# A change to a kernel

A Trainium2 kernel in raw Bass. Each change is traced through the code before it is run; then its result is given, and at the end why.

## The inputs

The reference program's inputs, by name, type and shape:

~~~text
x: float32 [625, 256]
src: int32 [20000]
dst: int32 [20000]
L0_gnn_W_l: float32 [256, 256]
L0_gnn_W_r: float32 [256, 256]
L0_gnn_b_r: float32 [256]
L0_mix_Wqkv: float32 [768, 256]
L0_mix_bqkv: float32 [768]
L0_mix_Wproj: float32 [256, 256]
L0_mix_bproj: float32 [256]
L0_mix_temperature: float32 [1, 8, 1, 1]
L0_ffn_W1: float32 [256, 1024]
L0_ffn_b1: float32 [1024]
L0_ffn_Wg: float32 [1024, 8]
L0_ffn_bg: float32 [8]
L0_ffn_Wd: float32 [8, 1024, 256]
L0_ffn_bd: float32 [8, 256]
~~~

## The kernel

This version passes the check below. Parts that the changes do not touch are left out, as marked.

~~~python
from contextlib import ExitStack
import concourse.bass as bass
from concourse import mybir
F32 = mybir.dt.float32
F16 = mybir.dt.float16
BF16 = mybir.dt.bfloat16
I32 = mybir.dt.int32
U32 = mybir.dt.uint32
ALU = mybir.AluOpType
ACT = mybir.ActivationFunctionType
AX = mybir.AxisListType
P = 128
LN_EPS = 1e-5
NORM_EPS = 1e-12
def gps_layer(nc, x, edges, w_qkv, b_qk, b_v, w_lr, b_r, w_proj, b_proj, temp,
              w1, b1, wg, bg, wd, bd, rows_sorted, out):
    N, C = out.shape
    TP = 125
    T = N // TP
    KC = C // P
    NCH = edges.shape[2]
    GC = 5
    NG = NCH // GC
    OHB = 7
    OHW = TP * (T - 1) + P
    H = temp.shape[1]
    D = C // H
    HG = P // D
    SC2 = float(D) ** 0.5
    SC = SC2 ** 0.5
    HID = w1.shape[2]
    KH = HID // P
    E = bg.shape[1]
    HALF = [(0, (N + 1) // 2), ((N + 1) // 2, N)]
    HW = HALF[0][1]
    BANK = 512
    SPLIT = [(0, BANK), (BANK, N)]
    EB = 4
    EVEN = 112
    assert (T + E - 1) % EB == 0 and EB <= T
    assert N == T * TP and NG * GC == NCH and H == 2 * HG
    with ExitStack() as ctx:
        def sb(name, shape, dt=F32):
            return ctx.enter_context(nc.sbuf_tensor(name, shape, dt))
        def sem(name):
            return ctx.enter_context(nc.semaphore(name))
        ps = ctx.enter_context(nc.psum_tensor("ps", [P, 8, BANK], F32))
        psf = ps[:, :, :].rearrange("p b n -> p (b n)")
        x_all = sb("x_all", [P, T, C])
        x_sb = x_all[0:TP]
        edges_sb = sb("edges_sb", [P, 2, NCH], I32)
        src_i, dst_i = edges_sb[0:TP, 0], edges_sb[0:TP, 1]
# ... lines 53 to 68 left out
        WD = E * KH * C
        OH = OHB * 2 * GC * OHW // 2
        BIG = 2 * KH * N
        assert OH + 6 * N <= WD + BIG and T * (N + 1) <= WD
        mem = sb("mem", [P, WD + BIG])
        wd_sb = mem[:, 0:WD].rearrange("p (e k c) -> p e k c", e=E, k=KH)
        big = mem[:, WD:WD + BIG]
        bd_sb = sb("bd_sb", [E, C])
        ident = sb("ident", [P, P])
# ... lines 78 to 80 left out
        ones_c = sb("ones_c", [P, P])
# ... lines 82 to 100 left out
        QB = P + 1
# ... lines 102 to 106 left out
        hT = big[:, 0:KH * N].rearrange("p (k n) -> p k n", k=KH)
        hT_step = big[:, KH * N:KH * N + EB * KH * TP].rearrange("p (b k n) -> p b k n", b=EB, k=KH)
# ... lines 109 to 112 left out
        RW = C + rows_sorted.shape[1]
        row = sb("row", [TP, T, RW])
        RK = rows_sorted.shape[1]
        x2n = row[:, :, 0:C]
        kept = row[:, :, C:C + RK]
        x2 = kept[:, :, 0:C]
        selp = kept[:, :, C:C + E]
# ... lines 120 to 132 left out
        MA = sb("MA", [P, 2, P])
        ks = sb("ks", [P, 2])
        vs = sb("vs", [P, 2])
        NGB = 4
# ... lines 137 to 140 left out
        PW = N + N % 2
        lgT = yT_sb[:, 0:N]
        selT = yT_sb[0:E, N:2 * N]
        perm = at_sb[0:TP, 0:T * PW // 2].bitcast(BF16).rearrange("p (t n) -> p t n", t=T)
        xs = qk_sb[0:TP, 0:3 * T * C // 2].bitcast(BF16).rearrange("p (i t c) -> p i t c", i=3, t=T)
        A = at_sb[0:TP, :].rearrange("p (t n) -> p t n", t=T)
        AT = big[0:TP, 0:T * N].rearrange("p (s n) -> p s n", s=T)
# ... lines 148 to 153 left out
        se = sb("se", [TP, T])
        eq = sb("eq", [TP, T, E])
        rk = sb("rk", [TP, T])
        tri = sb("tri", [TP, TP])
        tot = sb("tot", [TP, E, T])
# ... lines 159 to 163 left out
        STEPS = T + E - 1
# ... lines 165 to 171 left out
        stair = sb("stair", [1, 4, STEPS], I32)
# ... lines 173 to 181 left out
        in_bd = sem("in_bd")
# ... lines 183 to 242 left out
        x2_ready = sem("x2_ready")
        f_ps = sem("f_ps")
        h_ready = sem("h_ready")
        lg_ps = sem("lg_ps")
        ex_in = sem("ex_in")
        ex_ready = sem("ex_ready")
        rank_in = sem("rank_in")
        rank_ps = sem("rank_ps")
        pos_ready = sem("pos_ready")
        rows_sent = sem("rows_sent")
        rows_back = sem("rows_back")
        stair_ready = sem("stair_ready")
        hT_staged = sem("hT_staged")
        selT_ps = sem("selT_ps")
        selT_ready = sem("selT_ready")
        bd_ps = sem("bd_ps")
        acc_ready = sem("acc_ready")
        e_ps = sem("e_ps")
        out_sent = sem("out_sent")
        AW = TP + 1
        TW = (T - 1) * TP
        def a_last(t):
            return ps[:, 5 + t // 4, P * (t % 4):P * (t % 4) + AW]
        def sum_parts():
            for t in range(T):
                yield cum[:, t, 0:TW + 1], ps[0:TP, t, 0:TW + 1]
            yield cum[:, 0:4, TW + 1:N + 1], ps[0:TP, 5, :].rearrange("p (t n) -> p t n", n=P)[:, :, 1:AW]
            yield cum[:, 4, TW + 1:N + 1], ps[0:TP, 6, 1:AW]
        def at_block(s, t):
            return ps[0:TP, s, TP * t:TP * (t + 1)] if t < 4 else ps[0:TP, 5 + s // 4, TP * (s % 4):TP * (s % 4 + 1)]
        def at_parts():
            for s in range(T):
                yield AT[:, s, 0:TW], ps[0:TP, s, 0:TW]
            yield AT[:, 0:4, TW:N], ps[0:TP, 5, 0:TW].rearrange("p (s n) -> p s n", n=TP)
            yield AT[:, 4, TW:N], ps[0:TP, 6, 0:TP]
        def act_steps(g):
            return 5 if g == 0 else 4 if g % 3 == 1 else 3
        QKV_BANKS = (7, 4, 5, 6)
        JOB_M = 0
        JOB_QKT = JOB_M + 1
        JOB_U = JOB_QKT + T
        JOB_N = JOB_U + 4
        JOBS = JOB_N + 4
        FIRST = 3
        halves = [(hg, hf) for hg in range(2) for hf in range(2)]
        def groups_past(job):
            return [g for g in (OHB + 2 * job - 1, OHB + 2 * job) if OHB <= g < NG]
        def x_bank(j):
            return ps[:, 4 + j, :]
        def wide(b):
            return psf[:, BANK * b:BANK * b + T * P].rearrange("p (t n) -> p t n", n=P)[:, :, 0:TP]
        def x2T_bank(t):
            return ps[:, 4 + t % 4, 0:KC * TP].rearrange("p (c n) -> p c n", c=KC)
        RP_BANKS = ((0, 7), (2, 1))
        def tiles(row):
            return row.rearrange("p (t n) -> p t n", n=TP)
        units = [(hg, hf, m, pr) for hg in range(2) for hf in range(2) for m in range(T) for pr in range(2)]
        SLOTS = 3
        block = ctx.enter_context(nc.Block())
        @block.sync
        def _(sp):
            sp.dma_start(edges_sb[:, :, :], edges).then_inc(in_e, 16)
            sp.wait_ge(in_x, 16)
            sp.dma_start(wqkv_sb[:, :, :], w_qkv).then_inc(in_wqkv, 16)
            sp.dma_start(bqk_all[:, :], b_qk.partition_broadcast(P)).then_inc(in_bqk, 16)
            sp.dma_start(wlr_sb[:, :, :], w_lr).then_inc(in_wlr, 16)
            sp.dma_start(br_all[:, :], b_r.partition_broadcast(P)).then_inc(in_bias, 16)
            sp.dma_start(bproj_all[:, :], b_proj.partition_broadcast(P)).then_inc(in_bias, 16)
            sp.dma_start(temp_all[:, :], temp.partition_broadcast(P)).then_inc(in_bias, 16)
            sp.dma_start(bv_sb[:, :], b_v).then_inc(in_bv, 16)
            sp.dma_start(wproj_sb[:, :, :], w_proj).then_inc(in_wproj, 16)
            sp.dma_start(w1_sb[:, :, :], w1).then_inc(in_w1, 16)
            sp.dma_start(b1_sb[:, :], b1).then_inc(in_gate, 16)
            sp.wait_ge(wg_zero, 1)
            sp.dma_start(wg_sb[:, :, 0:E], wg).then_inc(in_gate, 16)
            sp.dma_start(bg_all[:, :], bg.partition_broadcast(P)).then_inc(in_gate, 16)
            sp.dma_start(bd_sb[:, :], bd).then_inc(in_bd, 16)
            sp.wait_ge(A_ready, T)
            for e in range(E):
                sp.dma_start(wd_sb[:, e, :, :], wd[:, e, :, :]).then_inc(in_wd, 16)
            sp.wait_ge(rows_sent, 16 * T)
            by_row = rows_sorted.rearrange("(t p) c -> p t c", p=TP)
            sp.dma_start(kept[0:EVEN], by_row[0:EVEN]).then_inc(rows_back, 16)
            sp.dma_start(kept[EVEN:TP], by_row[EVEN:TP]).then_inc(rows_back, 16)
        @block.gpsimd
        def _(pool):
            made = [0]
            def step(ins):
                made[0] += 1
                ins.then_inc(pool_chain, 1)
                pool.wait_ge(pool_chain, made[0])
            nc.gpsimd.memset(zeros[:, :], 0.0).then_inc(zeros_ready, 1)
            step(nc.gpsimd.iota(node_ids[:, :], pattern=[[1, OHW]], base=0, channel_multiplier=0,
                                allow_small_or_imprecise_dtypes=True))
            step(nc.gpsimd.iota(ids_m1[:, :], pattern=[[1, OHW]], base=-1, channel_multiplier=0,
                                allow_small_or_imprecise_dtypes=True))
            nc.gpsimd.iota(thr[:, :], pattern=[[TP, T + 1]], base=0, channel_multiplier=0,
                           allow_small_or_imprecise_dtypes=True).then_inc(ids_ready, 1)
            step(nc.gpsimd.memset(ident[:, :], 0.0))
            nc.gpsimd.affine_select(out=ident[:, :], in_=ident[:, :], compare_op=ALU.not_equal, fill=1.0,
                                    base=0, pattern=[[-1, P]], channel_multiplier=1).then_inc(ident_ready, 1)
            step(nc.gpsimd.memset(ones_c[:, :], 1.0))
            nc.gpsimd.iota(erank[:, :], pattern=[[-1, E]], base=E, channel_multiplier=0,
                           allow_small_or_imprecise_dtypes=True).then_inc(ranks_ready, 1)
            step(nc.gpsimd.memset(base_col[:, :], 2.0 * N * SC2 * SC2))
            step(nc.gpsimd.memset(qk[:, :, 2:4, P:QB], 1.0))
            step(nc.gpsimd.iota(step_m[:, :], pattern=[[1, STEPS]], base=-E, channel_multiplier=0,
                                allow_small_or_imprecise_dtypes=True))
            b4 = blk[:, :].rearrange("p (j d) -> p j d", d=D)
            step(nc.gpsimd.memset(blk[:, :], 1.0))
            step(nc.gpsimd.affine_select(out=b4, in_=b4, compare_op=ALU.is_ge, fill=0.0,
                                         base=0, pattern=[[-D, HG], [0, D]], channel_multiplier=1))
            step(nc.gpsimd.affine_select(out=b4, in_=b4, compare_op=ALU.is_ge, fill=0.0,
                                         base=D - 1, pattern=[[D, HG], [0, D]], channel_multiplier=-1))
            step(nc.gpsimd.memset(tri[:, :], 1.0))
            step(nc.gpsimd.affine_select(out=tri[:, :], in_=tri[:, :], compare_op=ALU.is_gt, fill=0.0,
                                         base=0, pattern=[[1, TP]], channel_multiplier=-1))
            nc.gpsimd.memset(z[:, :, C:C + 1], 1.0).then_inc(consts_ready, 1)
            pool.wait_ge(A_done, 1)
            pool.wait_ge(in_bias, 48)
            step(nc.gpsimd.tensor_tensor(br_sb[:, :], br_sb[:, :], bproj_sb[:, :], ALU.add))
            for t in range(T):
                ins = nc.gpsimd.tensor_tensor(xb[:, t, :], x_sb[:, t, :], br_sb[:, :], ALU.add)
            ins.then_inc(xb_ready, 1)
            nc.gpsimd.iota(node, pattern=[[TP, T]], base=0, channel_multiplier=1,
                           allow_small_or_imprecise_dtypes=True).then_inc(node_ready, 1)
            pool.wait_ge(node_ready, 1)
            pool.wait_ge(pos_ready, 1)
            for t in range(T):
                nc.gpsimd.indirect_dma_start(rows_sorted, bass.IndirectOffsetOnAxis(pos[:, t:t + 1], 0),
                                             kept[:, t, :], None).then_inc(rows_sent, 16)
            for t in range(T):
                pool.wait_ge(acc_ready, T + E + t)
                nc.gpsimd.indirect_dma_start(out, bass.IndirectOffsetOnAxis(node_u[:, t:t + 1], 0),
                                             x2[:, t, :], None).then_inc(out_sent, 16)
            pool.wait_ge(out_sent, 16 * T)
        @block.scalar
        def _(act):
            act.dma_start(x_all[:, :, :], x).then_inc(in_x, 16)
            act.wait_ge(root_ready, 1)
            nc.scalar.activation(root[:, :], root[:, :], ACT.Sqrt)
            def step_rows(g, first, last):
                for j in range(first, last):
                    ins = nc.scalar.activation(oh[:, g % OHB, 0, j, :], ids_m1[:, :], ACT.Sign,
                                               bias=half_src[:, g * GC + j:g * GC + j + 1])
                return ins
            def fill(g):
                if g >= OHB:
                    act.wait_ge(oh_free, g - OHB + 1)
                step_rows(g, 0, act_steps(g)).then_inc(steps_ready, 1)
            def fill_past(job):
                for g in groups_past(job):
                    fill(g)
            def square(t):
                act.wait_ge(qk_ready, t + 1)
                nc.scalar.activation(sq[:, t, :].rearrange("p (b c) -> p b c", b=4), qk[:, t, :, 0:P], ACT.Square
                                     ).then_inc(sq_ready, 1)
            act.wait_ge(ids_ready, 1)
            act.wait_ge(half_ready, 1)
            step_rows(0, 0, 3)
            act.wait_ge(var_ready, 1)
            nc.scalar.activation(rstd[:, :], rstd[:, :], ACT.Sqrt).then_inc(std_ready, 1)
            step_rows(0, 3, act_steps(0)).then_inc(steps_ready, 1)
            for j in range(3):
                own = slice(2 * TP * j, min(2 * TP * (j + 1), N))
                act.wait_ge(xT_ps, j + 1)
                nc.scalar.copy(xnT[:, :, own], x_bank(j)[:, 0:KC * (own.stop - own.start)].rearrange(
                    "p (c n) -> p c n", c=KC)).then_inc(xT_copied, 1)
# ... lines 411 to 413 left out
            for t in range(T):
                act.wait_ge(qkv_ps, T + t + 1)
                nc.scalar.copy(vz[:, t, 0:2 * C], ps[0:TP, QKV_BANKS[(T + t) % 4], :]).then_inc(vz_ready, 1)
                if t == 0:
                    act.wait_ge(sums_ready, 1)
                    nc.scalar.activation(nrm[:, :, 0, :], nrm[:, :, 0, :], ACT.Sqrt, scale=SC2)
                    nc.scalar.activation(nrm[:, :, 1, :], nrm[:, :, 1, :], ACT.Sqrt).then_inc(std_ready, 1)
# ... lines 421 to 423 left out
            for j in range(T):
                act.wait_ge(b7_full, JOB_QKT + j + 1)
                nc.scalar.copy(qkT[:, 4 * TP * j:4 * TP * (j + 1)], ps[:, 7, 0:4 * TP]).then_inc(b7_free, 1)
                fill_past(JOB_QKT + j)
            for j in range(4):
                fill_past(JOB_U + j)
            act.wait_ge(consts_ready, 1)
            for j, (hg, hf) in enumerate(halves):
                lo, hi = HALF[hf]
                act.wait_ge(b7_full, JOB_N + j + 1)
                nc.scalar.activation(rn[:, hg, lo:hi], ps[:, 7, 0:hi - lo], ACT.Identity, bias=base_col[:, :]
                                     ).then_inc(b7_free, 1)
                fill_past(JOB_N + j)
            act.wait_ge(A_done, 1)
            for n, (sums, banks) in enumerate(sum_parts()):
                if n % 2 == 0:
                    nc.scalar.copy(sums, banks).then_inc(A_copied_a, 1)
            for u, (hg, hf, m, pr) in enumerate(units):
                lo, hi = HALF[hf]
                w = hi - lo
                act.wait_ge(s_ps, u // 2 + 1)
                if u >= NGB:
                    act.wait_ge(g_used, (u - NGB) // 2 + 1)
                b = 2 * (u % SLOTS)
                nc.scalar.activation(gsq[:, u % NGB, :, 0:w], ps[0:TP, b:b + 2, 0:w], ACT.Square,
                                     bias=sc2_col[0:TP, :]).then_inc(g_ready, 1)
            for t in range(T):
                act.wait_ge(var2_ready, t + 1)
                nc.scalar.activation(rstd[:, t:t + 1], rstd[:, t:t + 1], ACT.Sqrt).then_inc(std2_ready, 1)
            for t in range(T):
                act.wait_ge(x2T_ps, t + 1)
                nc.scalar.copy(x2nT[:, :, TP * t:TP * (t + 1)], x2T_bank(t)).then_inc(x2T_ready, 1)
            act.wait_ge(in_gate, 48)
            def hidden(again):
                for k in range(KH):
                    act.wait_ge(f_ps, again * KH + k + 1)
                    nc.scalar.activation(hT[:, k, :], psf[:, 1024 * (k % 2):1024 * (k % 2) + N], ACT.Gelu,
                                         bias=b1_sb[:, k:k + 1]).then_inc(h_ready, 1)
            hidden(0)
            act.wait_ge(ex_in, 1)
            nc.scalar.activation(ex[:, :, :], lg[:, :, :], ACT.Exp).then_inc(ex_ready, 1)
            for c in range(KC):
                act.wait_ge(xsT_ps, c + 1)
                nc.scalar.copy(x2nT[:, c, :], psf[:, 1024 * c:1024 * c + N]).then_inc(xsT_ready, 1)
            hidden(1)
            act.wait_ge(stair_ready, 1)
            act.wait_ge(h_ready, 2 * KH)
            with act.Fori(0, STEPS // EB) as i:
                for b in range(EB):
                    first = act.value_load(stair[0:1, 1, bass.ds(i * EB + b, 1)], max_val=(T - 1) * TP)
                    act.wait_ge(e_ps, i * EB + (b + 1))
                    nc.scalar.copy(hT_step[:, b, :, :], hT[:, :, bass.ds(first, TP)]).then_inc(hT_staged, 1)
        @block.vector
        def _(dve):
            made = [0]
            def step(ins):
                made[0] += 1
                ins.then_inc(dve_chain, 1)
                dve.wait_ge(dve_chain, made[0])
            nc.vector.memset(root[:, :], 1.0).then_inc(root_ready, 1)
            step(nc.vector.memset(sc2_col[:, :], SC2))
            nc.vector.memset(wg_sb[:, :, :], 0.0).then_inc(wg_zero, 1)
            dve.wait_ge(in_e, 16)
            nc.vector.tensor_copy(src_f[:, :], src_i[:, :])
            step(nc.vector.tensor_copy(dst_f[:, :], dst_i[:, :]))
            nc.vector.tensor_scalar(half_src[:, :], src_f[:, :], -1.0, 0.5, ALU.mult, ALU.add).then_inc(half_ready, 1)
            dve.wait_ge(in_x, 16)
            for t in range(T):
# ... lines 492 to 495 left out
            step(ins)
            nc.vector.tensor_scalar(rstd[:, :], mv[:, :, 1], LN_EPS, None, ALU.add).then_inc(var_ready, 1)
            dve.wait_ge(ids_ready, 1)
            step(nc.vector.tensor_tensor(ge, dst_f[:, None, :].broadcast_to([TP, T + 1, NCH]),
# ... lines 500 to 502 left out
            for t in range(T):
                nc.vector.tensor_scalar(xn[:, t, :], x_sb[:, t, :], mv[:, t, 0:1], rstd[:, t:t + 1],
                                        ALU.subtract, ALU.mult).then_inc(xn_ready, 1)
            step(nc.vector.tensor_tensor(inr, ge[:, 0:T, :], ge[:, 1:T + 1, :], ALU.subtract))
            nc.vector.tensor_reduce(in_tile[:, :, :], inr.rearrange("p k (g j) -> p k g j", j=GC),
                                    AX.X, ALU.add).then_inc(flag_rows, 1)
            def fill(g):
                if g >= OHB:
                    dve.wait_ge(oh_free, g - OHB + 1)
                for j in range(GC):
                    col = g * GC + j
                    ins = nc.vector.tensor_scalar(oh[:, g % OHB, 1, j, :], node_ids[:, :], dst_f[:, col:col + 1], None,
                                                  ALU.is_equal)
                    if j >= act_steps(g):
                        ins = nc.vector.tensor_scalar(oh[:, g % OHB, 0, j, :], ids_m1[:, :], src_f[:, col:col + 1], 2.0,
                                                      ALU.is_ge, ALU.mult)
                ins.then_inc(oh_ready, 1)
            def fill_past(job):
                for g in groups_past(job):
                    fill(g)
            def biased(t):
                dve.wait_ge(qkv_ps, t + 1)
                nc.vector.tensor_tensor(qk[:, t, :, 0:P], ps[0:TP, QKV_BANKS[t % 4], :].rearrange("p (b c) -> p b c", b=4),
                                        bqk_sb[:, :].rearrange("p (b c) -> p b c", b=4), ALU.add).then_inc(qk_ready, 1)
            def head_sums(t):
                dve.wait_ge(sq_ready, t + 1)
                return nc.vector.tensor_reduce(nrm[:, t].rearrange("p w h -> p (w h)"),
                                               sq[:, t, :].rearrange("p (h d) -> p h d", d=D), AX.X, ALU.add)
# ... lines 531 to 539 left out
            nc.vector.tensor_scalar(flag_f[:, :, :], ps[0:1, 0, 0:T * NG].rearrange("p (k g) -> p k g", k=T),
                                    0.0, None, ALU.is_gt).then_inc(flag_read, 1)
            dve.wait_ge(flag_read, 1)
            ranks = erank[0:1, 0:T, None].broadcast_to([1, T, NG])
# ... lines 544 to 556 left out
            step(nc.vector.scalar_tensor_tensor(flag_g[:, :], flag_3[:, :], 128.0, flag_g[:, :], ALU.mult, ALU.add))
            nc.vector.tensor_scalar(flags[:, :], flag_g[:, :], float(E), None, ALU.add).then_inc(flags_ready, 1)
            head_sums(1)
            biased(3)
# ... lines 561 to 569 left out
            nc.vector.scalar_tensor_tensor(nrm[:, :, 0, :], nrm[:, :, 0, :], SC2,
                                           temp_sb[:, None, :].broadcast_to([TP, T, H]), ALU.mult, ALU.mult)
            nc.vector.tensor_scalar(nrm[:, :, 1, :], nrm[:, :, 1, :], SC, None, ALU.mult).then_inc(norms_ready, 1)
            dve.wait_ge(norms_ready, 1)
            for t in range(T):
# ... lines 575 to 590 left out
            for j, (hg, hf) in enumerate(halves):
                lo, hi = HALF[hf]
                dve.wait_ge(b7_full, JOB_U + j + 1)
                nc.vector.scalar_tensor_tensor(uq[:, hg, lo:hi], ps[:, 7, 0:hi - lo], ks[:, hg:hg + 1],
                                               qT[:, hg, lo:hi], ALU.add, ALU.mult).then_inc(b7_free, 1)
                fill_past(JOB_U + j)
            for j in range(4):
# ... lines 598 to 610 left out
            for k in range(4):
                hg, (lo, hi) = k // 2, HALF[k % 2]
                dve.wait_ge(g_used, T * (k + 1))
                nc.vector.scalar_tensor_tensor(yT[:, hg, lo:hi], ps[:, 6 + k % 2, 0:hi - lo], vs[:, hg:hg + 1],
                                               rn[:, hg, lo:hi], ALU.add, ALU.mult).then_inc(y_left, 1)
                dve.wait_ge(y_left, k + 1)
                nc.vector.tensor_scalar(yT[:, hg, lo:hi], yT[:, hg, lo:hi], bv_sb[:, hg:hg + 1], None, ALU.add
# ... lines 618 to 620 left out
            for n, (counts, blocks) in enumerate(at_parts()):
                dve.wait_ge(AT_ps, min(n + 1, T))
                nc.vector.tensor_copy(counts, blocks).then_inc(AT_copied, 1)
            dve.wait_ge(xb_ready, 1)
            for t in range(T + 1):
                if t < T:
# ... lines 627 to 630 left out
                    step(nc.vector.scalar_tensor_tensor(x2[:, t, :], a[:, 0:C], cnt[:, t:t + 1], xb[:, t, :],
                                                        ALU.mult, ALU.add))
                    nc.vector.tensor_tensor(x2[:, t, :], x2[:, t, :], rest[:, 0:C], ALU.add).then_inc(x2_ready, 1)
                    dve.wait_ge(x2_ready, t + 1)
                    step(nc.vector.bn_stats(bn[:, t, :], x2[:, t, :]))
# ... lines 636 to 638 left out
                if t >= 1:
                    dve.wait_ge(std2_ready, t)
                    step(nc.vector.reciprocal(rstd[:, t - 1:t], rstd[:, t - 1:t]))
                    nc.vector.tensor_scalar(x2n[:, t - 1, :], x2[:, t - 1, :], mv[:, t - 1, 0:1], rstd[:, t - 1:t],
                                            ALU.subtract, ALU.mult).then_inc(xn2_ready, 1)
            dve.wait_ge(xn2_ready, T)
            step(nc.vector.tensor_copy(xs[:, 0], x2n))
# ... lines 646 to 657 left out
            step(nc.vector.tensor_reduce(mx[:, :], lg[:, :, :], AX.X, ALU.max))
            mxb = mx[:, :, None].broadcast_to([TP, T, E])
            nc.vector.tensor_tensor(lg[:, :, :], lg[:, :, :], mxb, ALU.subtract).then_inc(ex_in, 1)
            dve.wait_ge(ex_in, 1)
            step(nc.vector.scalar_tensor_tensor(eq[:, :, :], lg[:, :, :], 0.0,
                                                erank[:, None, :].broadcast_to([TP, T, E]),
                                                ALU.is_equal, ALU.mult))
            step(nc.vector.tensor_reduce(rk[:, :], eq[:, :, :], AX.X, ALU.max))
            nc.vector.tensor_tensor(eq[:, :, :], eq[:, :, :], rk[:, :, None].broadcast_to([TP, T, E]),
                                    ALU.is_equal).then_inc(rank_in, 1)
            dve.wait_ge(rank_in, 1)
            dve.wait_ge(ex_ready, 1)
            step(nc.vector.tensor_reduce(se[:, :], ex[:, :, :], AX.X, ALU.add))
            step(nc.vector.reciprocal(se[:, :], se[:, :]))
            nc.vector.tensor_tensor(selp, eq[:, :, :], se[:, :, None].broadcast_to([TP, T, E]), ALU.mult)
            dve.wait_ge(rank_ps, 1)
            pre = ps[0:TP, 5, 0:T * E].rearrange("p (t e) -> p e t", e=E)
            step(nc.vector.tensor_copy(tot[:, :, :], ps[0:TP, 6, 0:T * E].rearrange("p (t e) -> p e t", e=E)))
            flat = [a[:, :, :].rearrange("p e t -> p (e t)") for a in (tot, inc)]
            step(nc.vector.tensor_tensor_scan(flat[1], ones_c[0:TP, 0:T * E], flat[0], 0.0, ALU.mult, ALU.add))
            step(nc.vector.tensor_tensor(at_e[:, :, :], inc[:, :, :], tot[:, :, :], ALU.subtract))
            step(nc.vector.tensor_tensor(at_e[:, :, :], at_e[:, :, :], pre, ALU.add))
            step(nc.vector.tensor_tensor(at_e[:, :, :], at_e[:, :, :], eq[:, :, :].rearrange("p t e -> p e t"),
                                         ALU.mult))
            step(nc.vector.tensor_reduce(pos_f[:, :], at_e[:, :, :].rearrange("p e t -> p t e"), AX.X, ALU.add))
            nc.vector.tensor_copy(pos[:, :], pos_f[:, :]).then_inc(pos_ready, 1)
            for t in range(T):
                nc.vector.tensor_scalar(perm[:, t, :], node_ids[:, 0:PW], pos_f[:, t:t + 1], None, ALU.is_equal
                                        ).then_inc(perm_ready, 1)
            step(nc.vector.tensor_tensor(past[:, :, :], inc[0:1, 0:E - 1, T - 1:T].broadcast_to([1, E - 1, T - 1]),
                                         thr[0:1, None, 1:T].broadcast_to([1, E - 1, T - 1]), ALU.is_gt))
            step(nc.vector.tensor_reduce(end_at[:, :], past[:, :, :], AX.X, ALU.add))
            step(nc.vector.tensor_tensor(end_at[:, :], end_at[:, :], erank[0:1, 0:E - 1], ALU.subtract))
            step(nc.vector.tensor_tensor(ended[:, :, :], step_m[:, :, None].broadcast_to([1, STEPS, E - 1]),
                                         end_at[:, None, :].broadcast_to([1, STEPS, E - 1]), ALU.is_gt))
            step(nc.vector.tensor_reduce(stair_e[:, :], ended[:, :, :], AX.X, ALU.add))
            step(nc.vector.scalar_tensor_tensor(stair_t[:, :], step_m[:, :], float(E), stair_e[:, :],
                                                ALU.add, ALU.subtract))
            nc.vector.tensor_copy(stair_f[:, 0, :], stair_e[:, :])
            nc.vector.tensor_scalar(stair_f[:, 1, :], stair_t[:, :], float(TP), None, ALU.mult)
            step(nc.vector.tensor_scalar(stair_f[:, 2, :], stair_t[:, :], float(RW), float(C), ALU.mult, ALU.add))
            step(nc.vector.scalar_tensor_tensor(stair_f[:, 3, :], stair_f[:, 2, :], float(C), stair_e[:, :],
                                                ALU.add, ALU.add))
            nc.vector.tensor_copy(stair[:, :, :], stair_f[:, :, :]).then_inc(stair_ready, 1)
            dve.wait_ge(rows_back, 32)
            nc.vector.tensor_copy(node_u[:, :], node)
            dve.wait_ge(selT_ps, 1)
            nc.vector.tensor_copy(tiles(selT), wide(5)[0:E]).then_inc(selT_ready, 1)
            for t in range(T):
                dve.wait_ge(bd_ps, t + 1)
                nc.vector.tensor_tensor(x2[:, t, :], x2[:, t, :], ps[0:TP, t, 0:C], ALU.add
                                        ).then_inc(acc_ready, 1)
            rows_flat = row[:, :, :].rearrange("p t c -> p (t c)")
            dve.wait_ge(stair_ready, 1)
            with dve.Fori(0, STEPS // EB) as i:
                for b in range(EB):
                    at_row = dve.value_load(stair[0:1, 2, bass.ds(i * EB + b, 1)], max_val=(T - 1) * RW + C)
                    at_prob = dve.value_load(stair[0:1, 3, bass.ds(i * EB + b, 1)], max_val=T * RW - 1)
                    tile_x2 = rows_flat[:, bass.ds(at_row, C)]
                    dve.wait_ge(e_ps, i * EB + (EB + b + 1))
                    dve.wait_ge(acc_ready, i * EB + (T + b))
                    nc.vector.scalar_tensor_tensor(tile_x2, ps[0:TP, b, 0:C], rows_flat[:, bass.ds(at_prob, 1)],
                                                   tile_x2, ALU.mult, ALU.add).then_inc(acc_ready, 1)
        @block.tensor
        def _(pe):
            mm = nc.tensor.matmul
            def zeroed(b):
                mm(ps[:, b, :], zeros[:, 0:P], zeros[:, :], start=True, stop=False, skip_group_check=True)
            pe.wait_ge(zeros_ready, 1)
            for n in range(18):
                zeroed(1 + n % 3)
            pe.wait_ge(ident_ready, 1)
            for j in range(3):
                first, last = 2 * j, min(2 * j + 2, T)
                pe.wait_ge(xn_ready, last)
                for c in range(KC):
                    for t in range(first, last):
                        at = TP * (c * (last - first) + t - first)
                        ins = nc.tensor.transpose(x_bank(j)[:, at:at + TP], xn[:, t, P * c:P * (c + 1)],
                                                  ident[0:TP, 0:TP])
                ins.then_inc(xT_ps, 1)
            def projected(n, t, parts):
                for lo, hi, w in parts:
                    for c in range(KC):
                        ins = mm(ps[0:TP, QKV_BANKS[n % 4], lo:hi], xnT[:, c, TP * t:TP * (t + 1)], w[:, c, :],
                                 start=(c == 0), stop=(c == KC - 1))
                ins.then_inc(qkv_ps, 1)
            pe.wait_ge(in_wqkv, 16)
            for t in range(T):
                pe.wait_ge(xT_copied, min(t // 2 + 1, 3))
                if 1 <= t < 4:
                    pe.wait_ge(xT_copied, t)
# ... lines 750 to 752 left out
                if t == 1:
                    pe.wait_ge(flag_rows, 1)
                    pe.wait_ge(ranks_ready, 1)
                    mm(ps[0:1, 0, 0:T * NG], ones_c[0:TP, 0:1], in_tile[:, :, :].rearrange("p k g -> p (k g)"),
                       start=True, stop=True).then_inc(flag_sum, 1)
            pe.wait_ge(in_wlr, 16)
            for t in range(T):
# ... lines 760 to 770 left out
            def group(g):
# ... lines 772 to 802 left out
                mm(ps[:, 6, 256:258], zeros[:, 0:P], zeros[:, 0:2], start=False, stop=False,
                   skip_group_check=True).then_inc(oh_free, 1)
            def groups_to(job):
                for g in range(FIRST + 2 * job, min(FIRST + 2 * job + 2, NG)):
                    group(g)
            def sums():
                for hg in range(2):
                    for t in range(T):
                        mm(ps[:, 7, QB * hg:QB * (hg + 1)], qk[:, t, 2 + hg, 0:P], qk[:, t, 2 + hg, :],
                           start=(t == 0), stop=(t == T - 1))
                for hg in range(2):
                    for t in range(T):
                        ins = mm(ps[:, 7, 2 * QB + hg:2 * QB + hg + 1], v[:, t, P * hg:P * (hg + 1)],
                                 ones_c[0:TP, 0:1], start=(t == 0), stop=(t == T - 1))
                ins.then_inc(b7_full, 1)
            def transposed_qk(j):
                for n in range(4 * j, 4 * j + 4):
                    part, t = n // T, n % T
                    ins = nc.tensor.transpose(ps[:, 7, TP * (n % 4):TP * (n % 4 + 1)],
                                              qk[:, t, part, 0:P], ident[0:TP, 0:TP])
                ins.then_inc(b7_full, 1)
# ... lines 824 to 833 left out
            for j, (hg, hf) in enumerate(halves):
                lo, hi = HALF[hf]
                pe.wait_ge(b7_free, JOB_U + j)
                mm(ps[:, 7, 0:hi - lo], MA[:, hg, :], qT[:, hg, lo:hi], start=True, stop=True).then_inc(b7_full, 1)
                groups_to(JOB_U + j)
            for j, (hg, hf) in enumerate(halves):
                lo, hi = HALF[hf]
                pe.wait_ge(b7_free, JOB_N + j)
                mm(ps[:, 7, 0:hi - lo], blk[:, :], uq[:, hg, lo:hi], start=True, stop=True).then_inc(b7_full, 1)
                groups_to(JOB_N + j)
            for g in range(FIRST + 2 * JOBS, NG):
# ... lines 845 to 912 left out
            for t in range(T):
                pe.wait_ge(xn2_ready, t + 1)
                if t >= 4:
                    pe.wait_ge(x2T_ready, t - 3)
                for c in range(KC):
                    ins = nc.tensor.transpose(x2T_bank(t)[:, c], x2n[:, t, P * c:P * (c + 1)], ident[0:TP, 0:TP])
                ins.then_inc(x2T_ps, 1)
            def hidden(again):
                for k in range(KH):
                    if k >= 2:
                        pe.wait_ge(h_ready, again * KH + k - 1)
                    if not again and k == KH // 2 + 2:
                        gate(0)
                    if again and k == KH - 1:
                        pe.wait_ge(rows_back, 32)
                        for t in range(T):
                            ins = nc.tensor.transpose(wide(5)[0:E, t, :], selp[:, t, :], ident[0:TP, 0:TP])
                        ins.then_inc(selT_ps, 1)
                    for lo, hi in SPLIT:
                        for c in range(KC):
                            ins = mm(psf[:, 1024 * (k % 2) + lo:1024 * (k % 2) + hi],
                                     w1_sb[:, c, P * k:P * (k + 1)], x2nT[:, c, lo:hi],
                                     start=(c == 0), stop=(c == KC - 1))
                    ins.then_inc(f_ps, 1)
            def gate(half):
                pe.wait_ge(h_ready, 4 * (half + 1))
                for lo, hi in SPLIT:
                    for i in range(4):
                        k = 4 * half + i
                        ins = mm(psf[D * i:D * (i + 1), 4 * BANK + lo:4 * BANK + hi], wg_sb[:, k, :], hT[:, k, lo:hi],
                                 start=(half == 0), stop=(half == 1), tile_position=(0, D * i),
                                 skip_group_check=True)
                if half:
                    ins.then_inc(lgT_ps, 1)
            pe.wait_ge(in_w1, 16)
            pe.wait_ge(in_gate, 48)
            pe.wait_ge(x2T_ready, T)
            hidden(0)
            gate(1)
            pe.wait_ge(lgT_copied, 1)
            for t in range(T):
                ins = mm(ps[0:TP, 4, E * t:E * (t + 1)], lgT[:, TP * t:TP * (t + 1)], part_sum[:, :],
                         start=True, stop=True)
            ins.then_inc(lg_ps, 1)
            pe.wait_ge(rank_in, 1)
            sel = eq[:, :, :].rearrange("p t e -> p (t e)")
            mm(ps[0:TP, 5, 0:T * E], tri[:, :], sel, start=True, stop=True)
            mm(ps[0:TP, 6, 0:T * E], ones_c[0:TP, 0:TP], sel, start=True, stop=True).then_inc(rank_ps, 1)
            pe.wait_ge(xs_ready, 1)
            pe.wait_ge(perm_ready, T)
            for c in range(KC):
                for lo, hi in SPLIT:
                    for n in range(3 * T):
                        ins = mm(psf[:, 1024 * c + lo:1024 * c + hi], xs[:, n // T, n % T, P * c:P * (c + 1)],
                                 perm[:, n % T, lo:hi], start=(n == 0), stop=(n == 3 * T - 1))
                ins.then_inc(xsT_ps, 1)
            pe.wait_ge(xsT_ready, KC)
            hidden(1)
            pe.wait_ge(h_ready, 2 * KH)
            pe.wait_ge(selT_ready, 1)
            pe.wait_ge(in_bd, 16)
            for t in range(T):
                mm(ps[0:TP, t, 0:C], selT[:, TP * t:TP * (t + 1)], bd_sb[:, :],
                   start=True, stop=True).then_inc(bd_ps, 1)
            pe.wait_ge(in_wd, 16 * E)
            pe.wait_ge(stair_ready, 1)
            pe.sem_inc(e_ps, EB)
            with pe.Fori(0, STEPS // EB) as i:
                for b in range(EB):
                    e = pe.value_load(stair[0:1, 0, bass.ds(i * EB + b, 1)], max_val=E - 1)
                    pe.wait_ge(hT_staged, i * EB + (b + 1))
                    pe.wait_ge(acc_ready, i * EB + (T - EB + b + 1))
                    for k in range(KH):
                        ins = mm(ps[0:TP, b, 0:C], hT_step[:, b, k, :],
                                 wd_sb[:, bass.ds(e, 1), k, :], start=(k == 0), stop=(k == KH - 1))
                    ins.then_inc(e_ps, 1)
_OUT = (625, 256)
def kernel(**inputs):
    import numpy as np
    import concourse.bacc as bacc
    from concourse.bass_utils import run_bass_kernel_spmd
    a = {k: np.asarray(v) for k, v in inputs.items()}
    def rows(w, k):
        return np.ascontiguousarray(w.reshape(k, 128, -1).transpose(1, 0, 2))
    def partitions(rows_of_tiles):
        return np.concatenate([rows_of_tiles, np.zeros((3,) + rows_of_tiles.shape[1:], rows_of_tiles.dtype)])
    tp = 125
    arrays = {
        "x": partitions(a["x"].reshape(-1, tp, 256).transpose(1, 0, 2)),
        "edges": partitions(np.stack([a[k].reshape(-1, tp).T for k in ("src", "dst")], axis=1)),
        "w_qkv": rows(a["L0_mix_Wqkv"].T, 2),
        "b_qk": a["L0_mix_bqkv"][:512].reshape(1, -1),
        "b_v": np.ascontiguousarray(a["L0_mix_bqkv"][512:].reshape(2, 128).T),
        "w_lr": rows(np.concatenate([a["L0_gnn_W_l"].T, a["L0_gnn_W_r"].T], axis=1), 2),
        "b_r": a["L0_gnn_b_r"].reshape(1, -1),
        "w_proj": rows(a["L0_mix_Wproj"].T, 2),
        "b_proj": a["L0_mix_bproj"].reshape(1, -1),
        "temp": a["L0_mix_temperature"].reshape(1, -1),
        "w1": rows(a["L0_ffn_W1"], 2),
        "b1": np.ascontiguousarray(a["L0_ffn_b1"].reshape(8, 128).T),
        "wg": rows(a["L0_ffn_Wg"], 8),
        "bg": a["L0_ffn_bg"].reshape(1, -1),
        "wd": np.ascontiguousarray(a["L0_ffn_Wd"].reshape(8, 8, 128, 256).transpose(2, 0, 1, 3)),
        "bd": np.ascontiguousarray(a["L0_ffn_bd"]),
    }
    nc = bacc.Bacc("TRN2", target_bir_lowering=False, num_devices=1)
    args = [nc.dram_tensor(f"in_{n}", v.shape, mybir.dt.from_np(v.dtype), kind="ExternalInput").ap()
            for n, v in arrays.items()]
    out = nc.dram_tensor("out_0", _OUT, F32, kind="ExternalOutput").ap()
    rows_sorted = nc.dram_tensor("rows_sorted", (625, 265), F32, kind="Internal").ap()
    gps_layer(nc, *args, rows_sorted, out)
    r = run_bass_kernel_spmd(nc, [{f"in_{n}": v for n, v in arrays.items()}], core_ids=[0])
    return r.results[0]["out_0"]
~~~

## The check

Each version is built for the chip and then run in the instruction-level simulator with its race detector on. The run must end, and the outputs must be finite and agree with the reference within bounds. A version can fail by a data race, a semaphore race, a deadlock, NaN or inf, wrong values, a read of memory that it has not written, or a refusal by the build. The simulator fills memory that was never written with NaN and refuses most reads of bytes that still belong to an earlier tile.

## Change 1, to the kernel above

~~~diff
--- before.py
+++ after.py
@@ -37,7 +37,7 @@
     SPLIT = [(0, BANK), (BANK, N)]
     EB = 4
     EVEN = 112
-    assert (T + E - 1) % EB == 0 and EB <= T
+    assert EB <= T
     assert N == T * TP and NG * GC == NCH and H == 2 * HG
     with ExitStack() as ctx:
         def sb(name, shape, dt=F32):
@@ -252,6 +252,9 @@
         rows_sent = sem("rows_sent")
         rows_back = sem("rows_back")
         stair_ready = sem("stair_ready")
+        selp_ready = sem("selp_ready")
+        bd_added = sem("bd_added")
+        first_staged = sem("first_staged")
         hT_staged = sem("hT_staged")
         selT_ps = sem("selT_ps")
         selT_ready = sem("selT_ready")
@@ -294,6 +297,10 @@
         def x2T_bank(t):
             return ps[:, 4 + t % 4, 0:KC * TP].rearrange("p (c n) -> p c n", c=KC)
         RP_BANKS = ((0, 7), (2, 1))
+        SELT_PARTS = ((7, 0, 4), (5, 4, 5))
+        FIRST_PARTS = ((0, KH // 2), (KH // 2, KH - 1), (KH - 1, KH))
+        def bd_bank(t):
+            return ps[0:TP, (2, 2, 3, 3, 6)[t], C * (t % 2):C * (t % 2 + 1)]
         def tiles(row):
             return row.rearrange("p (t n) -> p t n", n=TP)
         units = [(hg, hf, m, pr) for hg in range(2) for hf in range(2) for m in range(T) for pr in range(2)]
@@ -369,10 +376,11 @@
             pool.wait_ge(node_ready, 1)
             pool.wait_ge(pos_ready, 1)
             for t in range(T):
+                pool.wait_ge(bd_added, t + 1)
                 nc.gpsimd.indirect_dma_start(rows_sorted, bass.IndirectOffsetOnAxis(pos[:, t:t + 1], 0),
                                              kept[:, t, :], None).then_inc(rows_sent, 16)
             for t in range(T):
-                pool.wait_ge(acc_ready, T + E + t)
+                pool.wait_ge(acc_ready, E + t)
                 nc.gpsimd.indirect_dma_start(out, bass.IndirectOffsetOnAxis(node_u[:, t:t + 1], 0),
                                              x2[:, t, :], None).then_inc(out_sent, 16)
             pool.wait_ge(out_sent, 16 * T)
@@ -462,17 +470,20 @@
             hidden(0)
             act.wait_ge(ex_in, 1)
             nc.scalar.activation(ex[:, :, :], lg[:, :, :], ACT.Exp).then_inc(ex_ready, 1)
+            act.wait_ge(selT_ps, 1)
+            for bank, t0, t1 in SELT_PARTS:
+                ins = nc.scalar.copy(selT[:, TP * t0:TP * t1], ps[0:E, bank, 0:TP * (t1 - t0)])
+            ins.then_inc(selT_ready, 1)
             for c in range(KC):
                 act.wait_ge(xsT_ps, c + 1)
                 nc.scalar.copy(x2nT[:, c, :], psf[:, 1024 * c:1024 * c + N]).then_inc(xsT_ready, 1)
             hidden(1)
             act.wait_ge(stair_ready, 1)
             act.wait_ge(h_ready, 2 * KH)
-            with act.Fori(0, STEPS // EB) as i:
-                for b in range(EB):
-                    first = act.value_load(stair[0:1, 1, bass.ds(i * EB + b, 1)], max_val=(T - 1) * TP)
-                    act.wait_ge(e_ps, i * EB + (b + 1))
-                    nc.scalar.copy(hT_step[:, b, :, :], hT[:, :, bass.ds(first, TP)]).then_inc(hT_staged, 1)
+            for n in range(EB, STEPS):
+                first = act.value_load(stair[0:1, 1, n:n + 1], max_val=(T - 1) * TP)
+                act.wait_ge(e_ps, n - EB + 1)
+                nc.scalar.copy(hT_step[:, n % EB, :, :], hT[:, :, bass.ds(first, TP)]).then_inc(hT_staged, 1)
         @block.vector
         def _(dve):
             made = [0]
@@ -669,10 +680,11 @@
             dve.wait_ge(ex_ready, 1)
             step(nc.vector.tensor_reduce(se[:, :], ex[:, :, :], AX.X, ALU.add))
             step(nc.vector.reciprocal(se[:, :], se[:, :]))
-            nc.vector.tensor_tensor(selp, eq[:, :, :], se[:, :, None].broadcast_to([TP, T, E]), ALU.mult)
+            nc.vector.tensor_tensor(selp, eq[:, :, :], se[:, :, None].broadcast_to([TP, T, E]), ALU.mult
+                                    ).then_inc(selp_ready, 1)
             dve.wait_ge(rank_ps, 1)
-            pre = ps[0:TP, 5, 0:T * E].rearrange("p (t e) -> p e t", e=E)
-            step(nc.vector.tensor_copy(tot[:, :, :], ps[0:TP, 6, 0:T * E].rearrange("p (t e) -> p e t", e=E)))
+            pre = ps[0:TP, 4, P:P + T * E].rearrange("p (t e) -> p e t", e=E)
+            step(nc.vector.tensor_copy(tot[:, :, :], ps[0:TP, 4, 2 * P:2 * P + T * E].rearrange("p (t e) -> p e t", e=E)))
             flat = [a[:, :, :].rearrange("p e t -> p (e t)") for a in (tot, inc)]
             step(nc.vector.tensor_tensor_scan(flat[1], ones_c[0:TP, 0:T * E], flat[0], 0.0, ALU.mult, ALU.add))
             step(nc.vector.tensor_tensor(at_e[:, :, :], inc[:, :, :], tot[:, :, :], ALU.subtract))
@@ -684,6 +696,9 @@
             for t in range(T):
                 nc.vector.tensor_scalar(perm[:, t, :], node_ids[:, 0:PW], pos_f[:, t:t + 1], None, ALU.is_equal
                                         ).then_inc(perm_ready, 1)
+            for t in range(T):
+                dve.wait_ge(bd_ps, min(t - t % 2 + 2, T))
+                nc.vector.tensor_tensor(x2[:, t, :], x2[:, t, :], bd_bank(t), ALU.add).then_inc(bd_added, 1)
             step(nc.vector.tensor_tensor(past[:, :, :], inc[0:1, 0:E - 1, T - 1:T].broadcast_to([1, E - 1, T - 1]),
                                          thr[0:1, None, 1:T].broadcast_to([1, E - 1, T - 1]), ALU.is_gt))
             step(nc.vector.tensor_reduce(end_at[:, :], past[:, :, :], AX.X, ALU.add))
@@ -699,25 +714,25 @@
             step(nc.vector.scalar_tensor_tensor(stair_f[:, 3, :], stair_f[:, 2, :], float(C), stair_e[:, :],
                                                 ALU.add, ALU.add))
             nc.vector.tensor_copy(stair[:, :, :], stair_f[:, :, :]).then_inc(stair_ready, 1)
+            dve.wait_ge(stair_ready, 1)
+            firsts = [dve.value_load(stair[0:1, 1, n:n + 1], max_val=(T - 1) * TP) for n in range(EB)]
+            for k0, k1 in FIRST_PARTS:
+                dve.wait_ge(h_ready, KH + k1)
+                for n, first in enumerate(firsts):
+                    nc.vector.tensor_copy(hT_step[:, n, k0:k1, :], hT[:, k0:k1, bass.ds(first, TP)]
+                                          ).then_inc(first_staged, 1)
             dve.wait_ge(rows_back, 32)
             nc.vector.tensor_copy(node_u[:, :], node)
-            dve.wait_ge(selT_ps, 1)
-            nc.vector.tensor_copy(tiles(selT), wide(5)[0:E]).then_inc(selT_ready, 1)
-            for t in range(T):
-                dve.wait_ge(bd_ps, t + 1)
-                nc.vector.tensor_tensor(x2[:, t, :], x2[:, t, :], ps[0:TP, t, 0:C], ALU.add
-                                        ).then_inc(acc_ready, 1)
             rows_flat = row[:, :, :].rearrange("p t c -> p (t c)")
-            dve.wait_ge(stair_ready, 1)
-            with dve.Fori(0, STEPS // EB) as i:
-                for b in range(EB):
-                    at_row = dve.value_load(stair[0:1, 2, bass.ds(i * EB + b, 1)], max_val=(T - 1) * RW + C)
-                    at_prob = dve.value_load(stair[0:1, 3, bass.ds(i * EB + b, 1)], max_val=T * RW - 1)
-                    tile_x2 = rows_flat[:, bass.ds(at_row, C)]
-                    dve.wait_ge(e_ps, i * EB + (EB + b + 1))
-                    dve.wait_ge(acc_ready, i * EB + (T + b))
-                    nc.vector.scalar_tensor_tensor(tile_x2, ps[0:TP, b, 0:C], rows_flat[:, bass.ds(at_prob, 1)],
-                                                   tile_x2, ALU.mult, ALU.add).then_inc(acc_ready, 1)
+            for n in range(STEPS):
+                at_row = dve.value_load(stair[0:1, 2, n:n + 1], max_val=(T - 1) * RW + C)
+                at_prob = dve.value_load(stair[0:1, 3, n:n + 1], max_val=T * RW - 1)
+                tile_x2 = rows_flat[:, bass.ds(at_row, C)]
+                dve.wait_ge(e_ps, n + 1)
+                if n:
+                    dve.wait_ge(acc_ready, n)
+                nc.vector.scalar_tensor_tensor(tile_x2, ps[0:TP, 4 + n % EB, 0:C], rows_flat[:, bass.ds(at_prob, 1)],
+                                               tile_x2, ALU.mult, ALU.add).then_inc(acc_ready, 1)
         @block.tensor
         def _(pe):
             mm = nc.tensor.matmul
@@ -923,11 +938,6 @@
                         pe.wait_ge(h_ready, again * KH + k - 1)
                     if not again and k == KH // 2 + 2:
                         gate(0)
-                    if again and k == KH - 1:
-                        pe.wait_ge(rows_back, 32)
-                        for t in range(T):
-                            ins = nc.tensor.transpose(wide(5)[0:E, t, :], selp[:, t, :], ident[0:TP, 0:TP])
-                        ins.then_inc(selT_ps, 1)
                     for lo, hi in SPLIT:
                         for c in range(KC):
                             ins = mm(psf[:, 1024 * (k % 2) + lo:1024 * (k % 2) + hi],
@@ -956,11 +966,23 @@
             ins.then_inc(lg_ps, 1)
             pe.wait_ge(rank_in, 1)
             sel = eq[:, :, :].rearrange("p t e -> p (t e)")
-            mm(ps[0:TP, 5, 0:T * E], tri[:, :], sel, start=True, stop=True)
-            mm(ps[0:TP, 6, 0:T * E], ones_c[0:TP, 0:TP], sel, start=True, stop=True).then_inc(rank_ps, 1)
+            mm(ps[0:TP, 4, P:P + T * E], tri[:, :], sel, start=True, stop=True)
+            mm(ps[0:TP, 4, 2 * P:2 * P + T * E], ones_c[0:TP, 0:TP], sel, start=True, stop=True).then_inc(rank_ps, 1)
+            pe.wait_ge(selp_ready, 1)
+            for bank, t0, t1 in SELT_PARTS:
+                for t in range(t0, t1):
+                    ins = nc.tensor.transpose(ps[0:E, bank, TP * (t - t0):TP * (t - t0 + 1)], selp[:, t, :],
+                                              ident[0:TP, 0:TP])
+            ins.then_inc(selT_ps, 1)
+            pe.wait_ge(selT_ready, 1)
+            pe.wait_ge(in_bd, 16)
+            for t in range(T):
+                mm(bd_bank(t), selT[:, TP * t:TP * (t + 1)], bd_sb[:, :], start=True, stop=True).then_inc(bd_ps, 1)
             pe.wait_ge(xs_ready, 1)
             pe.wait_ge(perm_ready, T)
             for c in range(KC):
+                if c:
+                    pe.wait_ge(bd_added, T)
                 for lo, hi in SPLIT:
                     for n in range(3 * T):
                         ins = mm(psf[:, 1024 * c + lo:1024 * c + hi], xs[:, n // T, n % T, P * c:P * (c + 1)],
@@ -968,24 +990,21 @@
                 ins.then_inc(xsT_ps, 1)
             pe.wait_ge(xsT_ready, KC)
             hidden(1)
-            pe.wait_ge(h_ready, 2 * KH)
-            pe.wait_ge(selT_ready, 1)
-            pe.wait_ge(in_bd, 16)
-            for t in range(T):
-                mm(ps[0:TP, t, 0:C], selT[:, TP * t:TP * (t + 1)], bd_sb[:, :],
-                   start=True, stop=True).then_inc(bd_ps, 1)
             pe.wait_ge(in_wd, 16 * E)
             pe.wait_ge(stair_ready, 1)
-            pe.sem_inc(e_ps, EB)
-            with pe.Fori(0, STEPS // EB) as i:
-                for b in range(EB):
-                    e = pe.value_load(stair[0:1, 0, bass.ds(i * EB + b, 1)], max_val=E - 1)
-                    pe.wait_ge(hT_staged, i * EB + (b + 1))
-                    pe.wait_ge(acc_ready, i * EB + (T - EB + b + 1))
-                    for k in range(KH):
-                        ins = mm(ps[0:TP, b, 0:C], hT_step[:, b, k, :],
-                                 wd_sb[:, bass.ds(e, 1), k, :], start=(k == 0), stop=(k == KH - 1))
-                    ins.then_inc(e_ps, 1)
+            for n in range(STEPS):
+                e = pe.value_load(stair[0:1, 0, n:n + 1], max_val=E - 1)
+                if n >= EB:
+                    pe.wait_ge(hT_staged, n - EB + 1)
+                    pe.wait_ge(acc_ready, n - EB + 1)
+                for k in range(KH):
+                    if n < EB:
+                        for part, (k0, _) in enumerate(FIRST_PARTS):
+                            if k == k0:
+                                pe.wait_ge(first_staged, EB * part + n + 1)
+                    ins = mm(ps[0:TP, 4 + n % EB, 0:C], hT_step[:, n % EB, k, :],
+                             wd_sb[:, bass.ds(e, 1), k, :], start=(k == 0), stop=(k == KH - 1))
+                ins.then_inc(e_ps, 1)
 _OUT = (625, 256)
 def kernel(**inputs):
     import numpy as np
~~~

### Trace

**Step 1. The diff, in order.** Sizes: N=625, TP=125, T=5, C=256, KC=2, KH=8, E=8, STEPS=12, EB=4, P=128.
- The assert drops its divisibility term.
- `selp_ready`, `bd_added` and `first_staged` are new semaphores.
- `SELT_PARTS` uses banks 7 and 5, `FIRST_PARTS` splits k as 0:4, 4:7, 7:8, and `bd_bank` uses banks 2, 2, 3, 3, 6.
- Pool: each scatter waits `bd_added`; output waits fall from `T + E + t` to `E + t`.
- ACT: copies selT out of banks 7 and 5 before the xsT copies; its loop is unrolled for n=4..11.
- DVE: `selp_ready` added; `pre` and `tot` move to bank 4; the bias add moves before the scatter; DVE stages the first four hT slices; its step loop is unrolled over banks 4..7.
- PE: selT transposes move out of `hidden(1)`; rank products go to bank 4; bd products come before the xs products; the step loop is unrolled.

**Step 2. Rank products in bank 4.** PE writes columns 128:168 and 256:296; lg sat at 0:40. Could DVE still be reading lg there? PE waits `rank_in`, which DVE raises after its arithmetic on `lg`, later in its stream than the read-out in left-out lines. `start=True` clears bits, not data. Both products precede `rank_ps`, which DVE awaits before reading. The next write to bank 4 is step n=0, behind `perm_ready` = 5, issued on DVE after `pre` was consumed. No overlap.

**Step 3. selT transposes.** t=0..3 fill bank 7, columns 0:500; t=4 fills bank 5, columns 0:125, partitions 0:8. Bank 7 last held an x2T block (t=3), copied by ACT; PE waited `x2T_ready` = 5. Bank 5 held the lgT tail, and PE waited `lgT_copied`. The input `selp` is now covered by `selp_ready` on the producing instruction. ACT waits `selT_ps`, raised by the last transpose, and PE completes in program order. Two copies follow with the increment on the second; ACT is a strict FIFO. The target `yT_sb[0:E, N:2 * N]` is disjoint from `lgT`; its old yT content belonged to the projection, before `x2_ready`. Left-out lines could place another user there, which cannot be judged.

**Step 4. Waits around selT: a cycle?** PE waits `selp_ready`; DVE raises it after `ex_ready` and before waiting `rank_ps`, which PE has already issued. ACT raised `ex_ready` before waiting `selT_ps`. PE then waits `selT_ready`, ACT supplies it, and `in_bd` comes from a DMA issued before the `A_ready` wait. DVE's `bd_ps` wait stands after `perm_ready`, and PE asks for `perm_ready` only after the bd products. The chain is acyclic.

**Step 5. bd products.** Banks 2 and 3 were last read by `hidden(0)` at k=7; `gate(1)` waited `h_ready` 8. Bank 6 held an x2T block, closed by `x2T_ready`. Does DVE read bank 2 while PE writes its other half? The wait is `min(t - t % 2 + 2, T)`: 2, 2, 4, 4, 5. DVE therefore reads a bank only when both its halves exist. The second `start=True` in bank 2 clears the flag bits of the first half, yet that half is a finished single-matmul result and its data stay, as the Trainium skill's PSUM page says. The xs products for c=0 use banks 0 and 1; c=1 needs banks 2 and 3 and waits `bd_added` = 5. That wait also frees bank 6 for step n=2.

**Step 6. Does moving the bias change the values?** Previously selT came from sorted rows and bd was added in sorted order. Now both use original order, and `kept[:, t, :]` carries the already biased x2 together with selp and node. The same `pos` permutes all of them. The normalised input comes from `x2n`, computed earlier, so the bias does not leak into it. The result is the same up to ordinary rounding.

**Step 7. Hazards on `kept`.** The add reads x2 after DVE's own `x2_ready` wait. Scatter t waits `bd_added` t+1. While scatter 0 runs, DVE writes x2 of tile 1, which is different bytes. The return DMA overwrites selp, once read by PE: transposes → `selT_ps` → `selT_ready` → `bd_ps` → `bd_added` → `rows_sent` → SP. The removed PE wait on `rows_back` guarded only the moved transposes. DVE waits `rows_back` 32 before touching sorted rows. PE no longer needs them.

**Step 8. First staging on DVE.** `stair_ready` is awaited before the four loads. Copies wait `h_ready` 12, 15 and 16, matching k slices 0:4, 4:7 and 7:8 of the second pass. Increments reach 4, 8 and 12. PE at n=0 waits 1, 5, 9; at n=3 it waits 4, 8, 12. The order agrees. Could hT still hold first-pass data? Count 12 exists only once second-pass k=3 is written.

hT_step occupies big columns 5000:9000 and hT 0:5000. It is now written during `hidden(1)`, while PE still reads `x2nT`, `w1_sb` and b1. The declaration of `x2nT` is left out. An overlap there would race, but no printed line shows one. `x2nT` needs 1250 columns, and only 1000 remain beyond hT_step in big.

Deadlock: DVE now waits for `hidden(1)` before `rows_back`; that pass needs only PE and ACT, and neither waits for returned rows any more.

**Step 9. Unrolled steps.** Removing `sem_inc(e_ps, EB)` shifts every `e_ps` wait by 4. PE n=0 writes bank 4 and brings `e_ps` to 1; DVE waits 1 and raises `acc_ready` to 1. n=4: ACT waits `e_ps` 1 before overwriting slot 0 and raises `hT_staged` to 1; PE waits `hT_staged` 1 and `acc_ready` 1, then rewrites bank 4. n=7: all four counts are 4. n=11: ACT waits `e_ps` 8, PE waits 8 and 8, DVE waits `e_ps` 12 and `acc_ready` 11. `hT_staged` ends at 8. DVE on bank 4 and PE on bank 5 never meet.

PE lost its `h_ready` 16 wait. Steps n<4 get it through `first_staged`, and ACT retains its own for n≥4. Banks 5 and 7 were freed in step 4, bank 6 in step 5.

**Step 10. Output counts.** `acc_ready` lost its five bias increments. Pool waits 8..12, against the previous 13..17. Tile t finishes by step t+7, which is count t+8. Later steps touch later tiles. `node_u` is written ahead of the first accumulate on the same queue. The final count is 12.

**Step 11. Legality.** Four `firsts` registers stay live together; the others are used at once. fp32 PSUM writes stay within a bank: 500 columns at most for selT, and 512 for two bd halves. Three more semaphores are small growth. The shapes `[8,125]` and `[125,256]` match.

**Step 12. Weighing.** No printed line yields a fault. The riskiest new access is DVE reading banks 2, 3 and 6 while PE proceeds; it is closed by the paired `bd_ps` wait and by `pe.wait_ge(bd_added, T)`. The residue is placement in left-out lines, mainly `x2nT` against early hT_step writes, and register handling. The forecast is a pass.

Verdict before the run: it passes the check (chance of passing: 84 in 100).

### Result

The version passed the check. It also gave the right result on a Trainium2 chip.

## Why change 1 passed

A near version failed with a data race:

~~~text
PsumBankConflict: PSUM bank conflict (core 0): DVE READ(ps) and the earlier PE WRITE(ps) both use PSUM bank 2, partitions 0-31, and nothing orders them: the earlier instruction is PE instruction #812 and engine DVE is only synchronized with PE instructions through #811.
Prior Instruction I-9475 :  PE Matmult out=[dt.float32@ps_set+1280:[[4096, 125], [1, 256]]] in=[dt.float32@bd_sb_set:[[256, 8], [1, 256]], dt.float32@yT_sb_set+750:[[1290, 8], [1, 125]]] start_tensor_calc=True stop_tensor_calc=True tile_size=(32, 128) tile_position=(0, 0)  update:S[bd_ps]++1
[cut]
~~~

From that version to this one:

~~~diff
--- before.py
+++ after.py
@@ -698,5 +698,5 @@
                                         ).then_inc(perm_ready, 1)
             for t in range(T):
-                dve.wait_ge(bd_ps, t + 1)
+                dve.wait_ge(bd_ps, min(t - t % 2 + 2, T))
                 nc.vector.tensor_tensor(x2[:, t, :], x2[:, t, :], bd_bank(t), ALU.add).then_inc(bd_added, 1)
             step(nc.vector.tensor_tensor(past[:, :, :], inc[0:1, 0:E - 1, T - 1:T].broadcast_to([1, E - 1, T - 1]),
~~~

The easiest place to break is the `bd_bank` packing: `(2, 2, 3, 3, 6)` puts t=0 and t=1 in the two halves of bank 2, and t=2 and t=3 in bank 3. PE issues the five products one after another, with no wait for DVE between them. If DVE read half 0 of bank 2 after the first product, PE could be writing half 1 in the same bank and partitions. Disjoint columns do not help.

The near version waited `bd_ps` at `t + 1`. DVE's t=0 read was then synchronized only through PE #811, while #812 writes offset 1280 = 2 × 512 + 256, the t=1 half of bank 2. That is the reported conflict.

The passing line `dve.wait_ge(bd_ps, min(t - t % 2 + 2, T))` gives 2, 2, 4, 4, 5, so both halves of a bank are complete before either is read. The later PE writes to banks 2 and 3 by the c=1 products wait for `bd_added` at T.

The deciding rule comes from the message and the Trainium skill's PSUM page: two engines must be ordered by bank and 32-partition quadrant, not by address. That page also says that `start=True` on the second half clears flag bits, not data, so the first finished product survives.

The trace in hindsight. The forecast was right. Step 5 decided it: it asked whether DVE reads bank 2 while PE writes its other half, and closed that with the waits 2, 2, 4, 4, 5, which recount correctly. One detail of step 8 is false: PE does not read b1, since ACT reads `b1_sb` as the bias of its Gelu; nothing in the verdict rests on it. Steps 3 and 8 left open the placement of `yT_sb` users and of `x2nT` against the early `hT_step` writes, because those lines are left out; the simulator pass reports no race there. The register doubt of step 11 is also settled: the build accepted the loads and the chip gave the right result.

To carry over. When a change packs two matmul outputs into one PSUM bank and the same 32-partition quadrants, with no wait for the reader between the two writes, check that the reader on another engine waits for the last of these writes, not only for the half it reads, and that the next writer there waits for the reads.
